# DLRM tower: pairwise bilinear field interactions feeding a three-layer MLP

A Trainium2 kernel in raw Bass, and a series of changes to it. Each change is traced through the code, then its result is given.

`Plan` simulates the engines on the host and fixes every order; the engines then work through its lists for four blocks of 512 samples. Standing units ("F") are summed into `z_ps` by PE "sum" steps, and ACT copies the result into `z_sb`. Moving units ("R", "I") are summed over the embedding dimension by DVE, ACT or Pool into columns of `zb`, which has five 128-column slots; a "zr" step turns one such chunk, and ACT copies it into `z_sb`. `lay_mlp` lays the rows of W1 to match these places, and `layer_1` to `layer_3` run from `z_sb`. Up to the last block's tail all turning steps share the bank `turn_ps`: `turned` counts PE's turning steps, `turn_read` counts ACT's copies of them, and `zb_free` makes a sum wait on `turned` before it reuses a `zb` slot.

## The inputs

The reference program's inputs, by name, type and shape:

~~~text
dense_ctx: float32 [2048, 16]
ids: int32 [2048, 40]
tbl_0: float32 [1000, 64]
tbl_1: float32 [1250, 64]
tbl_2: float32 [1000, 64]
tbl_3: float32 [12500, 64]
tbl_4: float32 [12500, 64]
tbl_5: float32 [1000, 64]
tbl_6: float32 [1000, 64]
tbl_7: float32 [1000, 64]
tbl_8: float32 [12500, 64]
tbl_9: float32 [12500, 64]
tbl_10: float32 [1000, 64]
tbl_11: float32 [125000, 64]
tbl_12: float32 [1250, 64]
tbl_13: float32 [125000, 64]
tbl_14: float32 [1000, 64]
tbl_15: float32 [1250, 64]
tbl_16: float32 [1250, 64]
tbl_17: float32 [1250, 64]
tbl_18: float32 [125000, 64]
tbl_19: float32 [12500, 64]
tbl_20: float32 [1000, 64]
tbl_21: float32 [12500, 64]
tbl_22: float32 [1250, 64]
tbl_23: float32 [1000, 64]
tbl_24: float32 [1000, 64]
tbl_25: float32 [12500, 64]
tbl_26: float32 [1000, 64]
tbl_27: float32 [1000, 64]
tbl_28: float32 [1000, 64]
tbl_29: float32 [12500, 64]
tbl_30: float32 [1000, 64]
tbl_31: float32 [1000, 64]
tbl_32: float32 [1000, 64]
tbl_33: float32 [1000, 64]
tbl_34: float32 [1000, 64]
tbl_35: float32 [1000, 64]
tbl_36: float32 [1000, 64]
tbl_37: float32 [1250, 64]
tbl_38: float32 [1250, 64]
tbl_39: float32 [1000, 64]
W_top1: float32 [796, 512]
b_top1: float32 [512]
W_top2: float32 [512, 256]
b_top2: float32 [256]
W_top3: float32 [256, 1]
L0_rec_W: float32 [780, 64, 64]
~~~

## The kernel

This version passes the check below. Parts that the changes do not touch are left out, as marked.

~~~python
from contextlib import ExitStack
import concourse.bass as bass
import numpy as np
from concourse import mybir
ALU = mybir.AluOpType
ACT = mybir.ActivationFunctionType
AX = mybir.AxisListType
F32 = mybir.dt.float32
I32 = mybir.dt.int32
P = 128
FIELDS, DIM = 40, 64
DUOS = FIELDS // 2
QUADS = DUOS // 4
BLOCK = 512
SUBS = BLOCK // P
NB = 4
H1, H2 = 512, 256
M1, M2 = H1 // P, H2 // P
MOVED = [(0, 4, 4, 4, 7), (0, 4, 4, 7, 12), (0, 4, 4, 7, 12), (0, 4, 4, 7, 12)]
FOLD = 2 * 8
HALF = 2
X_SLOTS = 24
ROW_SLOTS = 12
WF_SLOTS, WR_SLOTS, WI_SLOTS = 4, 2, 2
U_SLOTS = 3
FPROD_SLOTS = 9
RPROD_SLOTS = {'V': 2, 'A': 3, 'P': 2}
HOT = 4
HOT_PARTS = 125
HOT_LOADS = [slice(0, 112), slice(112, 125)]
HOT_FIELDS = [2 * (DUOS - 1 - n) + par for n in range(HOT) for par in range(2)]
TABLE_ROWS = {32: 1000, 33: 1000, 34: 1000, 35: 1000, 36: 1000, 37: 1250, 38: 1250, 39: 1000}
HOT_SPLIT = [TABLE_ROWS[f] // HOT_PARTS for f in HOT_FIELDS]
HOT_AT = [DIM * sum(HOT_SPLIT[:i]) for i in range(len(HOT_SPLIT) + 1)]
HOT_STEPS = [(2 * n + par, c) for n in range(HOT) for c in range(max(HOT_SPLIT[2 * n:2 * n + 2]))
             for par in range(2) if c < HOT_SPLIT[2 * n + par]]
HOT_END = [max(i for i, (h, _) in enumerate(HOT_STEPS) if h // 2 == n) + 1 for n in range(HOT)]
HOT_SLOTS = 14
Z_TILES = 64
STRIPS = 4
Z_HALVES = Z_TILES // (2 * HALF)
DENSE = 16
class Shape:
    def __init__(self, moved):
        self.moved = moved
        self.standing = [("F", n, k) for n in range(DUOS) for k in range(moved[n // 4], n)]
        self.chunks = [(q, k) for q in range(QUADS) for k in range(moved[q])]
        self.moving = [unit for q in range(QUADS) for unit in
                       [("R", c, s) for c, (of, _) in enumerate(self.chunks) if of == q for s in range(SUBS)]
                       + [("I", q, 0)]]
        self.nf, self.nr, self.nc = len(self.standing), len(self.moving), len(self.chunks)
        self.halves, self.tiles = self.nf // HALF, 2 * self.nf
        self.inner_at = sum(moved[:QUADS - 1])
        self.zf = -(-self.tiles // Z_TILES)
        self.r_pairs = self.nc * FOLD + DUOS
        self.zr = -(-self.r_pairs // P)
        self.zk = self.zf + self.zr
        self.dense_chunk, self.dense_row = self.zk - 1, self.r_pairs % P
        assert self.nf % HALF == 0 and 0 < self.dense_row <= P - DENSE
        self.f_last = {n: max(f for f, (_, m, k) in enumerate(self.standing) if n in (m, k)) for n in range(DUOS)}
        self.r_last = {n: max(r for r, (kind, c, _) in enumerate(self.moving) if n in self.stands(kind, c))
                       for n in range(DUOS)}
        self.quad_r = {q: max(r for r, (kind, c, _) in enumerate(self.moving) if self.quad_of(kind, c) == q)
                       for q in range(QUADS)}
        self.until = [1 + max(r for r, (kind, n, _) in enumerate(self.moving)
                              if self.first_column(kind, n) < P * (c + 1)) for c in range(self.zr)]
    def quad_of(self, kind, n):
        return n if kind == "I" else self.chunks[n][0]
    def stands(self, kind, n):
        return list(range(4 * n, 4 * n + 4)) if kind == "I" else [self.chunks[n][1]]
    def first_column(self, kind, n):
        if kind == "I":
            return FOLD * self.inner_at + 4 * n if n < QUADS - 1 else FOLD * (self.nc + 1)
        return FOLD * (n + (n >= self.inner_at))
    def z_rows(self, k):
        if k == self.dense_chunk:
            return self.dense_row + DENSE
        return P if k < self.zf else min(P, self.r_pairs - P * (k - self.zf))
    def tile_pairs(self, f, half):
        _, n, k = self.standing[f]
        i, j = 2 * (DUOS - 1 - n) + half, 2 * (DUOS - 1 - k)
        return (i, j), (i, j + 1)
    def moving_pair(self, c, half, e):
        q, k = self.chunks[c]
        return 2 * (DUOS - 1 - 4 * q - e // 2) + e % 2, 2 * (DUOS - 1 - k) + half
KINDS = sorted(set(MOVED))
SHAPES = [Shape(moved) for moved in MOVED]
KIND_OF = [KINDS.index(moved) for moved in MOVED]
ZK, ZR = max(shape.zk for shape in SHAPES), max(shape.zr for shape in SHAPES)
Z_RING = 9 - ZR
ZB_SLOTS = 5
def starts(counts):
    return [sum(counts[:b]) for b in range(NB + 1)]
F_FROM, R_FROM = starts([shape.nf for shape in SHAPES]), starts([shape.nr for shape in SHAPES])
HALF_FROM, Z_FROM = starts([shape.halves for shape in SHAPES]), starts([shape.zf for shape in SHAPES])
ZR_FROM = starts([shape.zr for shape in SHAPES])
F_CHUNKS = [(b, c) for b in range(NB) for c in range(SHAPES[b].halves)]
R_CHUNKS = [(b, c) for b in range(NB) for c in range(SHAPES[b].nc)]
ZR_CHUNKS = [(b, c) for b in range(NB) for c in range(SHAPES[b].zr)]
KIND_F = [sum(Shape(moved).halves for moved in KINDS[:i]) for i in range(len(KINDS))]
KIND_R = [sum(Shape(moved).nc for moved in KINDS[:i]) for i in range(len(KINDS))]
W1_COLS, W2_COLS = ZK * H1, M1 * H2
def pair_index(i, j):
    return i * (2 * FIELDS - i - 1) // 2 + j - i - 1
def z_place(t):
    k, r = divmod(t, Z_TILES)
    return k, r % STRIPS, 2 * (r // STRIPS)
def inner_pair(n):
    return 2 * (DUOS - 1 - n), 2 * (DUOS - 1 - n) + 1
def lay_standing(w):
    out = []
    for shape in map(Shape, KINDS):
        part = np.zeros((shape.halves, P, HALF, P), np.float32)
        for f in range(shape.nf):
            for half in range(2):
                for par, pair in enumerate(shape.tile_pairs(f, half)):
                    part[f // HALF, half * DIM:(half + 1) * DIM, f % HALF,
                         par * DIM:(par + 1) * DIM] = w[pair_index(*pair)]
        out.append(part.reshape(shape.halves, P, HALF * P))
    return np.concatenate(out)
def lay_moving(w):
    out = []
    for shape in map(Shape, KINDS):
        part = np.zeros((shape.nc, P, 8, DIM), np.float32)
        for c in range(shape.nc):
            for half in range(2):
                for e in range(8):
                    part[c, half * DIM:(half + 1) * DIM, e] = w[pair_index(*shape.moving_pair(c, half, e))].T
        out.append(part.reshape(shape.nc, P, 8 * DIM))
    return np.concatenate(out)
def lay_inner(w):
    out = np.zeros((QUADS, P, 2, DIM), np.float32)
    for q in range(QUADS):
        for a in range(4):
            one = w[pair_index(*inner_pair(4 * q + a))]
            half = a // 2
            out[q, half * DIM:(half + 1) * DIM, a % 2] = one.T if half else one
    return out.reshape(QUADS, P, 2 * DIM)
def lay_mlp(w1, b1, w2, b2, w3):
    out = []
    n_pairs = FIELDS * (FIELDS - 1) // 2
    for shape in map(Shape, KINDS):
        lay1 = np.zeros((P, ZK, H1), np.float32)
        for t in range(shape.tiles):
            k, strip, r = z_place(t)
            for par, pair in enumerate(shape.tile_pairs(t // 2, t % 2)):
                lay1[32 * strip + r + par, k] = w1[pair_index(*pair)]
        for c in range(shape.nc):
            for a in range(FOLD):
                row = shape.first_column("R", c) + a
                lay1[row % P, shape.zf + row // P] = w1[pair_index(*shape.moving_pair(c, a // 8, a % 8))]
        for n in range(DUOS):
            row = shape.first_column("I", n // 4) + n % 4
            lay1[row % P, shape.zf + row // P] = w1[pair_index(*inner_pair(n))]
        lay1[shape.dense_row:shape.dense_row + DENSE, shape.dense_chunk] = w1[n_pairs:]
        lay2 = w2.reshape(M1, P, H2).transpose(1, 0, 2)
        out.append(np.concatenate([lay1.reshape(P, -1), lay2.reshape(P, -1), b1.reshape(M1, P).T,
                                   b2.reshape(M2, P).T, w3.reshape(M2, P).T], axis=1))
    return np.stack(out)
T_UNIT, T_ROUND, T_DUO, T_PASS = 0.858, 0.858, 0.49, 0.858
T_TURN = {"main": {"sum": 0.10, "turn": 0.10}, "sum": {"main": 0.21, "turn": 0.10},
          "turn": {"main": 0.21, "sum": 0.10}}
T_PROD, T_VSUM, T_PART, T_COPY, T_RELU = 1.131, 1.131, 0.48, 0.58, 0.69
T_GATHER, T_ROWS, T_FOLD = 1.25, 2.5, 3.65
T_PACE, T_PACE_FIRST, PACE_OVER, AHEAD_OF = 1.25, 1.6, 6, 1.0
LAG_PE, LAG_DVE, LAG_ACT, LAG_POOL = 0.225, 0.15, 0.09, 0.08
T_FIRST = 4.3
T_INNER = 1.78
T_HOT, T_BUILD, T_TABLE, T_TABLES = 0.423, 0.535, 8.5, 1.6
LEAD, LEAST, ROWS_LEAD = 8, 2, 5
STALL, GAP, SOON = 0.02, 0.2, 0.1
MLP_GAP, MLP_PACE = 5, 20
AHEAD, BEHIND = 0, 4
BACK = 2
SUM_LEAST, SUM_MOST, SUM_WAIT, FOLLOW = 1, 3, 0.2, 0
CHAIN = 0
A_MOST, P_MOST, V_MOST = 2, 2, 1
def tail_of(b):
    return [("l1", b, m) for m in range(M1)] + [("l2", b, m) for m in range(M2)] + [("l3", b, 0)]
def z_before(b, k):
    old = Z_FROM[b] + k - Z_RING
    if old < 0:
        return None
    of = max(a for a in range(NB) if Z_FROM[a] <= old)
    assert of < b or k >= SHAPES[b].zf
    return of if of < b else None
class Plan:
    def __init__(self):
        self.order, self.pool, self.dve, self.act = [], [], [], []
        self.units, self.owner = [], {}
        self.pe_t, self.dve_t, self.act_t, self.pool_t = 0.0, 0.0, 0.0, T_FIRST
        self.prod_at, self.half_at, self.z_at = [], [], []
        self.rsum_at, self.copied, self.arrived, self.turned_at = {}, {}, {}, []
        self.bank_at = 0.0
        self.queue = {e: [] for e in "VAP"}
        self.mine = {e: [] for e in "VAP"}
        self.parts = []
        self.gathered, self.built = 2 * SUBS * HOT, 0
        self.gather_at, self.main_at, self.paced, self.after = [], [], 0, 0
        self.need = 0
        self.f_units, self.r_units = [], []
        self.mode = "main"
        self.steps_at, self.builds_at = [], []
        self.done = {}
    def rows_free(self, v):
        old = v - ROW_SLOTS
        if old < 0:
            return 0.0
        if old >= len(self.turned_at):
            return None
        b, n = divmod(old, DUOS)
        r = R_FROM[b] + SHAPES[b].quad_r[n // 4]
        if r >= len(self.r_units):
            return None
        return max(self.turned_at[old], self.prod_at[self.r_units[r]])
    def run_pool(self, until):
        while self.pool_t < until:
            v, part = divmod(self.gathered, 2 * SUBS)
            free = self.rows_free(v) if v < DUOS * NB else None
            fold = self.queue["P"][0] if self.queue["P"] else None
            fold_at = max(self.pool_t, self.prod_at[fold]) if fold is not None else None
            hurry = v - self.need < ROWS_LEAD
            gather_at = None
            if free is not None:
                gather_at = max(self.pool_t, free)
                if len(self.gather_at) >= PACE_OVER:
                    gather_at = max(gather_at, self.gather_at[-PACE_OVER] + PACE_OVER * T_PACE)
            if gather_at is not None and (fold is None or gather_at <= fold_at and hurry or
                                          gather_at + T_GATHER < fold_at or gather_at <= fold_at):
                if gather_at >= until:
                    return
                if v >= DUOS:
                    while self.after < len(self.main_at) and self.main_at[self.after] <= gather_at - AHEAD_OF:
                        self.after += 1
                self.pool.append(("gather", v, part, self.after if self.after > self.paced else 0))
                self.paced = max(self.paced, self.after)
                self.gather_at.append(gather_at)
                self.pool_t = gather_at + (T_PACE_FIRST if v < DUOS else T_GATHER)
                self.gathered += 1
                if part == 2 * SUBS - 1:
                    self.arrived[v] = self.pool_t + T_ROWS
            elif fold is not None:
                if fold_at >= until:
                    return
# ... lines 245 to 247 left out
    def fold(self):
        u = self.queue["P"].pop(0)
        self.pool.append(("sum", u, 0, 0))
        self.pool_t = max(self.pool_t, self.prod_at[u]) + T_FOLD
        self.rsum_at[u] = self.pool_t + LAG_POOL
    def part(self):
        u, j = self.parts.pop(0)
        self.act.append(("part", u, j))
        self.act_t = max(self.act_t, self.prod_at[u]) + T_PART
        if j + 2 == FOLD:
            self.rsum_at[u] = self.act_t + LAG_ACT
    def run_act(self, until):
        while self.parts and max(self.act_t, self.prod_at[self.parts[0][0]]) < until:
            self.part()
    def do_act(self, what, ready, time):
        self.run_act(ready)
        self.act.append(what)
        self.act_t = max(self.act_t, ready) + time
        return self.act_t + LAG_ACT
    def vsum(self):
        u = self.queue["V"].pop(0)
        self.dve.append(("sum", u))
        self.dve_t = max(self.dve_t, self.prod_at[u] - LAG_DVE) + T_VSUM
        self.rsum_at[u] = self.dve_t + LAG_DVE
    def slot_free(self, e):
# ... lines 273 to 278 left out
        if e == "A":
            n = sum(w <= u for w, _ in self.parts)
            return max(self.act_t, self.prod_at[u]) + n * T_PART
        if e == "P":
            return max(self.pool_t, self.prod_at[u]) + T_FOLD * (1 + self.queue["P"].index(u))
        return self.dve_t + T_VSUM
    def take(self, u, ready):
        b, kind, n, _ = self.units[u]
        if kind != "F":
            first = DUOS * b + 4 * SHAPES[b].quad_of(kind, n)
            ready = max(ready, *(self.arrived[v] for v in range(first, first + 4)))
            e = self.owner[u] = self.owner_of(ready)
        while self.queue["V"] and max(self.dve_t, self.prod_at[self.queue["V"][0]] - LAG_DVE) + GAP <= ready:
            self.vsum()
        if kind != "F":
            mine = self.mine[e]
            if len(mine) >= RPROD_SLOTS[e]:
                old = mine[-RPROD_SLOTS[e]]
                while old not in self.rsum_at:
                    if e == "A":
                        self.part()
# ... lines 300 to 307 left out
            if e == "A":
                self.parts += [(u, j) for j in range(0, FOLD, 2)]
        else:
            f = len(self.f_units)
# ... lines 312 to 317 left out
    def owner_of(self, ready):
        at = max(ready, self.dve_t)
        v = self.gathered // (2 * SUBS)
        idle = self.rows_free(v) is None if v < DUOS * NB else True
        backlog = len(self.parts) * T_PART + max(0.0, self.act_t - at)
        if self.slot_free("A") <= at and backlog <= A_MOST * T_PART * FOLD / 2:
            return "A"
        if self.slot_free("P") <= at and len(self.queue["P"]) < P_MOST and (v - self.need >= ROWS_LEAD or idle):
            return "P"
        return "V"
    def turn_to(self, mode):
        return 0.0 if self.mode == mode else T_TURN[self.mode][mode]
    def duo_ready(self):
        v = len(self.turned_at)
        if v >= DUOS * NB:
            return None
        if v < HOT:
            return T_TABLE + T_TABLES * 2 * v
        if v not in self.arrived:
            return None
        if v >= X_SLOTS:
# ... lines 339 to 368 left out
    def build(self):
        i = self.built
        ready = T_TABLE + T_TABLES * HOT_STEPS[i][0]
        if i >= HOT_SLOTS:
            ready = max(ready, self.steps_at[i - HOT_SLOTS])
        self.dve_t = max(self.dve_t, ready) + T_BUILD
        self.builds_at.append(self.dve_t + LAG_DVE)
        self.built += 1
    def do_back(self, n):
        self.order.append(("back", 0, n))
        self.pe_t = max(self.pe_t + self.turn_to("turn"), self.bank_at, self.copied[n]) + T_DUO
        self.mode = "turn"
        self.arrived[n] = self.bank_at = self.do_act(("copy", ("back", 0, n)), self.pe_t + LAG_PE, T_COPY)
    def next_half(self):
        h = len(self.half_at)
        if h >= HALF_FROM[NB]:
            return None
        b = max(a for a in range(NB) if HALF_FROM[a] <= h)
        return b, h - HALF_FROM[b]
    def half_ready(self, b, h):
        f = F_FROM[b] + HALF * h + HALF - 1
        if f >= len(self.f_units):
            return None
        at = self.prod_at[self.f_units[f]]
        return max(at, self.z_at[-1]) if h % Z_HALVES == 0 and self.z_at else at
    def sums_ready(self, at):
        if self.next_half() is None:
            return 0
        b, h = self.next_half()
        n, stop = 0, min(SHAPES[b].halves, (h // Z_HALVES + 1) * Z_HALVES)
        while h + n < stop:
            ready = self.half_ready(b, h + n)
            if ready is None or ready > at:
                break
            n, at = n + 1, at + T_ROUND
        return n
    def do_sums(self, n):
        b, h = self.next_half()
        self.order.append(("sum", b, h, n))
        t = self.pe_t + self.turn_to("sum")
        for i in range(n):
            t = max(t, self.half_ready(b, h + i)) + T_ROUND
            self.half_at.append(t + LAG_PE)
        self.pe_t, self.mode = t, "sum"
        end = h + n
        if end % Z_HALVES == 0 or end == SHAPES[b].halves:
            k = (end - 1) // Z_HALVES
            ready = self.half_at[-1]
            if z_before(b, k) is not None:
                ready = max(ready, self.done["l1", z_before(b, k), M1 - 1])
            self.z_at.append(self.do_act(("z", b, k), ready, T_COPY))
        return b if end == SHAPES[b].halves else None
    def must_step(self, steps, unit):
        if unit and unit[1] != "F":
            b = unit[0]
            c = ZR_FROM[b] + SHAPES[b].first_column(*unit[1:3]) // P - ZB_SLOTS
            if c >= 0 and ("zr", *ZR_CHUNKS[c]) not in self.done:
                return True
        if self.next_half() is None or not steps or steps[0][0] not in ("zr", "l1"):
            return False
        b, h = self.next_half()
        old = z_before(b, h // Z_HALVES)
        if old is None or ("l1", old, M1 - 1) in self.done or h % Z_HALVES < Z_HALVES - 4:
            return False
        return steps[0][0] == "zr" or self.step_ready(steps[0]) is not None
    def step_ready(self, ev):
        what, b, n = ev
        at = self.bank_at
        if what == "zr":
            if b and ("l1", b - 1, M1 - 1) not in self.done:
                return None
            if len(self.r_units) < R_FROM[b] + SHAPES[b].until[n]:
                return None
            for u in self.r_units[R_FROM[b]:R_FROM[b + 1]]:
                if SHAPES[b].first_column(*self.units[u][1:3]) < P * (n + 1):
                    if u not in self.rsum_at:
                        return None
                    at = max(at, self.rsum_at[u])
        elif what == "l1":
            at = max(at, self.z_at[Z_FROM[b + 1] - 1]) if len(self.z_at) >= Z_FROM[b + 1] else None
        return at
    def do_step(self, ev):
        what, b, n = ev
        self.order.append(ev)
        if what == "zr":
            while self.step_ready(ev) is None:
                late = [u for u in self.r_units if u not in self.rsum_at and self.units[u][0] == b]
                e = self.owner[late[0]]
                if e == "A":
# ... lines 458 to 460 left out
                else:
                    self.fold()
        passes = {"zr": T_DUO / T_PASS, "l1": SHAPES[b].zk, "l2": M1, "l3": M2}[what]
        ready = self.step_ready(ev)
        self.pe_t = max(self.pe_t + self.turn_to("turn"), ready) + T_PASS * passes
        self.mode = "turn"
        self.done[ev] = self.pe_t + LAG_PE
        self.bank_at = self.do_act(("copy", ev), self.done[ev], T_COPY if what in ("zr", "l3") else T_RELU)
    def do_unit(self, unit):
        u, b = len(self.units), unit[0]
        v = DUOS * b + (unit[2] if unit[1] == "F" else SHAPES[b].stands(*unit[1:3])[-1])
        t = max(self.pe_t + self.turn_to("main"), self.copied[v])
        if u >= U_SLOTS:
            at = self.prod_at[u - U_SLOTS]
            if at > t:
                t = at + 0.1
        self.units.append(unit)
        self.order.append(("unit", b, u))
        self.pe_t, self.mode = t + (T_INNER if unit[1] == "I" else T_UNIT), "main"
        self.main_at.append(self.pe_t)
        self.take(u, self.pe_t + LAG_PE)
    def choose(self, b, f, r):
# ... lines 483 to 490 left out
        relaxed = r_known and self.slot_free("A") <= self.pe_t + T_UNIT and len(self.parts) <= 6
        if r_known and (not f_known or due > 0 or due > -AHEAD and relaxed):
            if f_known and due < BEHIND and not relaxed and len(self.queue["V"]) > V_MOST:
                return (b, *shape.standing[f])
            return (b, *shape.moving[r])
        return (b, *shape.standing[f]) if f_known else None
    def run(self):
        steps, step_u, back = [], -MLP_PACE, list(range(HOT))
        for b in range(NB):
            shape, base, f, r = SHAPES[b], DUOS * b, 0, 0
            steps += [("zr", b, c) for c in range(shape.zr)]
            while f < shape.nf or r < shape.nr:
                self.need = base + shape.standing[min(f, shape.nf - 1)][1]
                self.run_pool(self.pe_t)
                self.run_act(self.pe_t)
                u, turned = len(self.units), len(self.turned_at)
                unit = self.choose(b, f, r)
                stall = self.prod_at[u - U_SLOTS] - self.pe_t if u >= U_SLOTS else 0.0
                if unit:
                    v = base + (unit[2] if unit[1] == "F" else shape.stands(*unit[1:3])[-1])
                    stall = max(stall, self.copied[v] - self.pe_t)
                while unit is None and turned not in self.arrived and turned >= HOT:
                    self.run_pool(self.pool_t + 2.0)
                duo_at = self.duo_ready()
                step_at = self.step_ready(steps[0]) if steps and turned > self.need + LEAST else None
                soon = self.pe_t + max(stall, SOON)
                ready = self.sums_ready(self.pe_t + SUM_WAIT)
                wanted = turned < base + DUOS + LEAD and duo_at is not None
                full = len(self.f_units) - FPROD_SLOTS
                if self.must_step(steps, unit):
                    what = "step"
                elif back and turned >= HOT and (stall > STALL or u >= BACK) and self.bank_at <= soon:
                    what = "back"
                elif unit and unit[1] == "F" and full >= 0 and full // HALF >= len(self.half_at):
                    what = "sum"
                elif unit is None:
                    what = "sum" if duo_at is None or ready and duo_at > self.pe_t + 1 else "duo"
                elif wanted and duo_at <= soon and turned <= self.need + LEAST and (
                        stall > STALL or turned <= self.need + 1 and f < shape.nf and
                        base + shape.standing[min(f + 3, shape.nf - 1)][1] >= turned):
                    what = "duo"
                elif step_at is not None and u - step_u >= MLP_PACE and step_at <= soon and (
                        stall > 0 or self.mode != "main"):
                    what = "step"
                elif self.mode == "turn" and FOLLOW and ready >= FOLLOW:
                    what = "sum"
                elif self.mode != "main" and wanted and duo_at <= self.pe_t + 0.15 and turned <= self.need + CHAIN:
                    what = "duo"
                elif stall > STALL and ready >= SUM_LEAST:
                    what = "sum"
                elif stall > STALL and wanted and duo_at <= soon and turned <= self.need + LEAD:
                    what = "duo"
                elif stall > STALL and step_at is not None and step_at <= soon and u - step_u >= MLP_GAP:
                    what = "step"
                else:
                    what = "unit"
                if what == "sum":
                    summed = self.do_sums(min(max(1, ready), SUM_MOST))
                    if summed is not None:
                        at = sum(ev[0] != "zr" or ev[1] <= summed for ev in steps)
                        steps[at:at] = tail_of(summed)
                elif what == "back":
                    self.do_back(back.pop(0))
                elif what == "duo":
                    self.do_duo()
                elif what == "step":
                    ev = steps.pop(0)
                    self.do_step(ev)
                    step_u = u if ev[0] != "zr" else step_u
                else:
                    self.do_unit(unit)
                    if unit[1] == "F":
                        f += 1
                    else:
                        r += 1
        while self.next_half() is not None:
            b, h = self.next_half()
            self.do_sums(min(SHAPES[b].halves, (h // Z_HALVES + 1) * Z_HALVES) - h)
        for ev in steps + tail_of(NB - 1):
            self.do_step(ev)
        while self.parts:
# ... lines 572 to 577 left out
PLAN = Plan().run()
ORDER, POOL, OWNER, ALL = PLAN.order, PLAN.pool, PLAN.owner, PLAN.units
F_UNITS = [u for u, (_, kind, _, _) in enumerate(ALL) if kind == "F"]
R_UNITS = [u for u, (_, kind, _, _) in enumerate(ALL) if kind == "R"]
I_UNITS = [u for u, (_, kind, _, _) in enumerate(ALL) if kind == "I"]
F_AT = {u: f for f, u in enumerate(F_UNITS)}
R_AT = {u: r for r, u in enumerate(R_UNITS)}
I_AT = {u: i for i, u in enumerate(I_UNITS)}
SUMMED = {e: [u for u in range(len(ALL)) if OWNER.get(u) == e] for e in "VAP"}
SUM_AT = {u: i for e in "VAP" for i, u in enumerate(SUMMED[e])}
TURN_AT = {ev: i for i, ev in enumerate(ev for ev in ORDER if ev[0] not in ("unit", "sum"))}
def unit_after(ev):
    return next(n for what, _, n, *_ in ORDER[ORDER.index(ev):] if what == "unit")
W1_AFTER = {unit_after(("l1", b, M1 - 1)): b for b in range(NB - 1) if KIND_OF[b] != KIND_OF[b + 1]}
def last_use(b, n):
    return max(u for u, (c, kind, m, k) in enumerate(ALL)
               if c == b and (n in (m, k) if kind == "F" else n in SHAPES[b].stands(kind, m)))
LAST_USE = {(b, n): last_use(b, n) for b in range(NB) for n in range(DUOS)}
def last_rows_use(b, q):
    return max(u for u, (c, kind, n, _) in enumerate(ALL) if c == b and kind != "F" and SHAPES[b].quad_of(kind, n) == q)
ROWS_USE = {(b, q): last_rows_use(b, q) for b in range(NB) for q in range(QUADS)}
def dlrm_tower(nc, dense_t, ids, first_ids, tables, mlp_w, w_standing, w_moving, w_inner, out):
    first_tail = TURN_AT["l1", NB - 1, 0]
    with ExitStack() as ctx:
        def sb(name, shape, dt=F32):
            return ctx.enter_context(nc.sbuf_tensor(name, shape, dt))
        def psum(name, shape):
            return ctx.enter_context(nc.psum_tensor(name, shape, F32))
        def sem(name):
            return ctx.enter_context(nc.semaphore(name))
# ... lines 608 to 616 left out
        rprod = {e: sb(f"rprod_{e}", [P, RPROD_SLOTS[e], 2, 8 * DIM]) for e in "VAP"}
        zb = sb("zb", [P, ZB_SLOTS, SUBS, P])
        acts = sb("acts", [P, Z_RING + ZR + M1 + M2, BLOCK])
        mlp_sb = sb("mlp_sb", [P, W1_COLS + W2_COLS + M1 + M2 + M2])
        ident = sb("ident", [P, P])
        ones = sb("ones", [P, 62])
        ids_all = sb("ids_all", [P, SUBS * NB, FIELDS], I32)
        row_of = sb("row_of", [P, 2, max(HOT_SPLIT)])
        z_sb = acts[:, 0:Z_RING + ZR, :]
        h1_sb = acts[:, Z_RING + ZR:Z_RING + ZR + M1, :]
        h2_sb = acts[:, Z_RING + ZR + M1:Z_RING + ZR + M1 + M2, :]
        pause = zb[:, ZB_SLOTS - 1, 0:2, :].rearrange("p s c -> p (s c)")
        hot = acts
        hot_ids = [(rows[:, h, :, :].rearrange("p s c -> p (s c)") if h < 4
                    else rprod["P"][:, (h - 4) // 2, (h - 4) % 2, :]) for h in range(2 * HOT)]
        y_row = h1_sb[0:1, 0, :]
        w1_sb = mlp_sb[:, 0:W1_COLS].rearrange("p (k n) -> p k n", k=ZK)
        w2_sb = mlp_sb[:, W1_COLS:W1_COLS + W2_COLS].rearrange("p (k n) -> p k n", k=M1)
        tables_sb = mlp_sb[0:HOT_PARTS, 0:HOT_AT[-1]]
        small = W1_COLS + W2_COLS
        b1_sb = mlp_sb[:, small:small + M1]
        b2_sb = mlp_sb[:, small + M1:small + M1 + M2]
        w3_sb = mlp_sb[:, small + M1 + M2:small + M1 + 2 * M2]
        ids_in = sem("ids_in")
        mlp_in = sem("mlp_in")
# ... lines 642 to 667 left out
        def rows_turn(v):
            return v // ROW_SLOTS + (v % ROW_SLOTS >= HOT)
        def x_slot(b, n):
            return (DUOS * b + n) % X_SLOTS
        def z_slot(b, k):
            zf = SHAPES[b].zf
            return (Z_FROM[b] + k) % Z_RING if k < zf else Z_RING + k - zf
        def zb_chunk(u):
            b, kind, n, _ = ALL[u]
            k, column = divmod(SHAPES[b].first_column(kind, n), P)
            return ZR_FROM[b] + k, column
        def zb_free(engine, u):
            k, _ = zb_chunk(u)
            if k >= ZB_SLOTS:
                engine.wait_ge(turned, TURN_AT["zr", *ZR_CHUNKS[k - ZB_SLOTS]] + 1)
            elif k == ZB_SLOTS - 1:
                engine.wait_ge(paused, 2 * SUBS * (DUOS - HOT))
        def sum_at(u, j):
            _, kind, _, s = ALL[u]
            k, column = zb_chunk(u)
            if kind == "I":
                s, j = j % SUBS, j // SUBS
            return zb[:, k % ZB_SLOTS, s, column + j:column + j + 1]
        def sums_at(u):
            _, kind, _, s = ALL[u]
            k, column = zb_chunk(u)
            if kind == "I":
                return zb[:, k % ZB_SLOTS, :, column:column + 4].rearrange("p s a -> p a s")
            return zb[:, k % ZB_SLOTS, s:s + 1, column:column + FOLD]
        def products_of(u):
            e = OWNER[u]
            return rprod[e][:, SUM_AT[u] % RPROD_SLOTS[e]]
        block = ctx.enter_context(nc.Block())
        @block.sync
        def _(sp):
            sp.dma_start(ids_all[:], ids).then_inc(ids_in, 16)
            def load_standing(c):
                if c >= WF_SLOTS:
                    sp.wait_ge(mains_done, F_UNITS[HALF * (c - WF_SLOTS + 1) - 1] + 1)
                b, of = F_CHUNKS[c]
                sp.dma_start(wf_ring[:, c % WF_SLOTS, :],
                             w_standing[KIND_F[KIND_OF[b]] + of]).then_inc(wf_in[c % WF_SLOTS], 16)
            def load_moving(c):
                if c >= WR_SLOTS:
                    sp.wait_ge(mains_done, R_UNITS[SUBS * (c - WR_SLOTS + 1) - 1] + 1)
                b, of = R_CHUNKS[c]
                sp.dma_start(wr_ring[:, c % WR_SLOTS, :],
                             w_moving[KIND_R[KIND_OF[b]] + of]).then_inc(wr_in[c % WR_SLOTS], 16)
            def load_inner(i):
                if i >= WI_SLOTS:
                    sp.wait_ge(mains_done, I_UNITS[i - WI_SLOTS] + 1)
                sp.dma_start(wi_ring[:, i % WI_SLOTS, :], w_inner[i % QUADS]).then_inc(wi_in[i % WI_SLOTS], 16)
            def load_table(h):
                f, at = HOT_FIELDS[h], HOT_AT[h]
                sp.dma_start(hot_ids[h].bitcast(I32),
                             first_ids[h:h + 1, :].partition_broadcast(P)).then_inc(hot_ids_in[h], 16)
                table = tables[f].rearrange("(p r) d -> p (r d)", p=HOT_PARTS)
                for parts in HOT_LOADS:
                    sp.dma_start(mlp_sb[parts, at:at + DIM * HOT_SPLIT[h]], table[parts, :]).then_inc(hot_in[h], 16)
# ... lines 727 to 736 left out
            for u, (b, kind, _, _) in enumerate(ALL):
# ... lines 738 to 748 left out
                if u in W1_AFTER:
                    old = W1_AFTER[u]
                    sp.wait_ge(turned, TURN_AT["l1", old, M1 - 1] + 1)
                    sp.dma_start(mlp_sb[:, 0:W1_COLS], mlp_w[KIND_OF[old + 1]][:, 0:W1_COLS]).then_inc(mlp_in, 16)
        @block.gpsimd
        def _(pool):
# ... lines 755 to 758 left out
            for i, split in enumerate(sorted(set(HOT_SPLIT))):
                nc.gpsimd.iota(row_of[:, i, 0:split], pattern=[[1, split]], base=0, channel_multiplier=split,
                               allow_small_or_imprecise_dtypes=True).then_inc(rows_known, 1)
            def gather(v, part, after):
                b, n = divmod(v, DUOS)
# ... lines 764 to 806 left out
        def _(pe):
            def bank_for(ev, use):
                if use > first_tail:
                    return u_ps[:, use - first_tail - 1, :]
                if use:
                    pe.wait_ge(turn_read, use)
                return turn_ps
# ... lines 814 to 833 left out
            copied = set()
            def unit(b, u):
                _, kind, n, k = ALL[u]
                of = [n] if kind == "F" else SHAPES[b].stands(kind, n)
# ... lines 838 to 873 left out
            def back(n):
                ev = ("back", 0, n)
                bank = bank_for(ev, TURN_AT[ev])
                pe.wait_ge(turn_read, TURN_AT["duo", 0, n] + 1)
                for s in range(SUBS):
                    op = pe.transpose(bank[:, s * P:(s + 1) * P], x[:, x_slot(0, n), s * P:(s + 1) * P], ident[:])
                op.then_inc(turned, 1)
# ... lines 881 to 908 left out
            def layer_1(b, m):
# ... lines 910 to 912 left out
                if m == 0:
                    pe.wait_ge(mlp_in, 16 * (1 + sum(KIND_OF[a] != KIND_OF[a + 1] for a in range(b))))
                    pe.wait_ge(z_read, Z_FROM[b + 1])
                    pe.wait_ge(turn_read, TURN_AT["zr", b, shape.zr - 1] + 1)
                    pe.wait_ge(dense_in, 16 * (b + 1))
                for k in range(shape.zk):
# ... lines 919 to 922 left out
            def layer_2(b, m):
                ev = ("l2", b, m)
                bank = bank_for(ev, TURN_AT[ev])
                for k in range(M1):
                    if m == 0:
                        pe.wait_ge(turn_read, TURN_AT["l1", b, k] + 1)
                    op = pe.matmul(bank[:, :], w2_sb[:, k, m * P:(m + 1) * P], h1_sb[:, k, :], start=(k == 0),
                                   stop=(k == M1 - 1))
                op.then_inc(turned, 1)
            def layer_3(b):
                ev = ("l3", b, 0)
                bank = bank_for(ev, TURN_AT[ev])
                for k in range(M2):
                    pe.wait_ge(turn_read, TURN_AT["l2", b, k] + 1)
                    op = pe.matmul(bank[0:1, :], w3_sb[:, k:k + 1], h2_sb[:, k, :], start=(k == 0),
                                   stop=(k == M2 - 1))
                op.then_inc(turned, 1)
# ... lines 940 to 959 left out
        def _(dve):
# ... lines 961 to 965 left out
            def build(i):
# ... lines 967 to 969 left out
                if i >= HOT_SLOTS:
# ... lines 971 to 973 left out
                    else:
                        dve.wait_ge(hot_used, old + 1 - sum(end <= old for end in HOT_END))
                split = sorted(set(HOT_SPLIT)).index(HOT_SPLIT[h])
                nc.vector.tensor_scalar(hot[0:HOT_PARTS, i % HOT_SLOTS, :], hot_ids[h][0:HOT_PARTS, :],
# ... lines 978 to 1017 left out
            def sum_over_d(u):
                zb_free(dve, u)
                dve.wait_ge(prods_done, u + 1)
                to = sums_at(u)
                of = products_of(u).rearrange("p h (e d) -> p (h e) d", d=DIM)
                nc.vector.tensor_reduce(to, of.rearrange("p (a s) d -> p a s d", a=to.shape[1]),
                                        AX.X, ALU.add).then_inc(r_sums["V"], 1)
# ... lines 1025 to 1034 left out
        def _(act):
            def bank_of(ev):
                use = TURN_AT[ev]
                act.wait_ge(turned, use + 1)
                return turn_ps if use <= first_tail else u_ps[:, use - first_tail - 1, :]
            def convert_ids(n):
                for h in range(2 * n, 2 * n + 2):
                    act.wait_ge(hot_ids_in[h], 16)
                    nc.scalar.copy(hot_ids[h], hot_ids[h].bitcast(I32)).then_inc(hot_ids_known, 1)
            def load_dense(b):
                row = SHAPES[b].dense_row
                act.dma_start(z_sb[row:row + DENSE, z_slot(b, SHAPES[b].dense_chunk), :],
                              dense_t[:, BLOCK * b:BLOCK * (b + 1)]).then_inc(dense_in, 16)
            def duo(b, n):
                bank = bank_of(("duo", b, n))
                v = DUOS * b + n
                if v >= X_SLOTS:
                    act.wait_ge(prods_done, LAST_USE[divmod(v - X_SLOTS, DUOS)] + 1)
                nc.scalar.copy(x[:, v % X_SLOTS, :], bank[:, :]).then_inc(turn_read, 1)
                if v + 2 < HOT:
                    convert_ids(v + 2)
                if v == HOT - 1:
                    load_dense(0)
            def back(n):
                bank = bank_of(("back", 0, n))
                nc.scalar.copy(rows[:, n, :, :].rearrange("p s c -> p (s c)"), bank[:, :]).then_inc(turn_read, 1)
            def sum_over_d(u, first):
                if first == 0:
                    zb_free(act, u)
                    act.wait_ge(prods_done, u + 1)
                of = products_of(u).rearrange("p h (e d) -> p (h e) d", d=DIM)
                for j in range(first, first + 2):
                    op = nc.scalar.activation(of[:, j, :], of[:, j, :], ACT.Copy,
                                              accum_out=sum_at(u, j))
                if first + 2 == FOLD:
                    op.then_inc(r_sums["A"], 1)
            def move_z(b, k):
                act.wait_ge(sums_done, HALF_FROM[b] + min(Z_HALVES * (k + 1), SHAPES[b].halves))
                old = z_before(b, k)
                if old is not None:
                    act.wait_ge(turned, TURN_AT["l1", old, M1 - 1] + 1)
                nc.scalar.copy(z_sb[:, z_slot(b, k), :], z_ps[:]).then_inc(z_read, 1)
            def move_zr(b, c):
                bank = bank_of(("zr", b, c))
                columns = min(P, SHAPES[b].r_pairs - P * c)
                nc.scalar.copy(z_sb[0:columns, z_slot(b, SHAPES[b].zf + c), :], bank[0:columns, :]).then_inc(turn_read, 1)
            def layer(ev):
                what, b, m = ev
# ... lines 1083 to 1102 left out
            for what, *which in PLAN.act:
# ... lines 1104 to 1107 left out
                else:
# ... lines 1109 to 1115 left out
                    else:
                        layer(ev)
            act.wait_ge(y_out, 16 * NB)
def kernel(**inputs):
    import concourse.bacc as bacc
# ... lines 1121 to 1123 left out
    def dram(name, a):
        arrays[name] = np.ascontiguousarray(a)
        return nc.dram_tensor(name, a.shape, mybir.dt.from_np(arrays[name].dtype), kind="ExternalInput").ap()
# ... lines 1127 to 1138 left out
    out = nc.dram_tensor("out_y", (batch, 1), F32, kind="ExternalOutput").ap()
# ... lines 1140 to 1143 left out
~~~

## The check

Each version is built for the chip and then run in the instruction-level simulator with its race detector on. The run must end, and the outputs must be finite and agree with the reference within bounds. A version can fail by a data race (a PSUM bank conflict among them), a semaphore race, a deadlock, NaN or inf, wrong values, a read of memory that it has not written, or a refusal by the build. The simulator fills memory that was never written with NaN and refuses most reads of bytes that still belong to an earlier tile.

## Change 1, to the kernel above

~~~diff
--- before.py
+++ after.py
@@ -16,7 +16,7 @@
 NB = 4
 H1, H2 = 512, 256
 M1, M2 = H1 // P, H2 // P
-MOVED = [(0, 4, 4, 4, 7), (0, 4, 4, 7, 12), (0, 4, 4, 7, 12), (0, 4, 4, 7, 12)]
+MOVED = [(0, 4, 3, 4, 6), (0, 4, 5, 5, 12), (0, 4, 5, 5, 12), (0, 4, 5, 5, 12)]
 FOLD = 2 * 8
 HALF = 2
 X_SLOTS = 24
@@ -69,9 +69,7 @@
     def stands(self, kind, n):
         return list(range(4 * n, 4 * n + 4)) if kind == "I" else [self.chunks[n][1]]
     def first_column(self, kind, n):
-        if kind == "I":
-            return FOLD * self.inner_at + 4 * n if n < QUADS - 1 else FOLD * (self.nc + 1)
-        return FOLD * (n + (n >= self.inner_at))
+        return FOLD * self.nc + 4 * n if kind == "I" else FOLD * n
     def z_rows(self, k):
         if k == self.dense_chunk:
             return self.dense_row + DENSE
@@ -162,19 +160,19 @@
           "turn": {"main": 0.21, "sum": 0.10}}
 T_PROD, T_VSUM, T_PART, T_COPY, T_RELU = 1.131, 1.131, 0.48, 0.58, 0.69
 T_GATHER, T_ROWS, T_FOLD = 1.25, 2.5, 3.65
-T_PACE, T_PACE_FIRST, PACE_OVER, AHEAD_OF = 1.25, 1.6, 6, 1.0
+T_PACE, T_PACE_FIRST, PACE_OVER, AHEAD_OF = 1.6, 1.6, 6, 1.0
 LAG_PE, LAG_DVE, LAG_ACT, LAG_POOL = 0.225, 0.15, 0.09, 0.08
 T_FIRST = 4.3
 T_INNER = 1.78
 T_HOT, T_BUILD, T_TABLE, T_TABLES = 0.423, 0.535, 8.5, 1.6
-LEAD, LEAST, ROWS_LEAD = 8, 2, 5
-STALL, GAP, SOON = 0.02, 0.2, 0.1
+LEAD, LEAST, ROWS_LEAD = 8, 1, 7
+STALL, GAP, SOON = 0.05, 0.2, 0.3
 MLP_GAP, MLP_PACE = 5, 20
-AHEAD, BEHIND = 0, 4
+AHEAD, BEHIND = 2, 25
 BACK = 2
-SUM_LEAST, SUM_MOST, SUM_WAIT, FOLLOW = 1, 3, 0.2, 0
+SUM_LEAST, SUM_MOST, SUM_WAIT, FOLLOW = 1, 2, 0.0, 0
 CHAIN = 0
-A_MOST, P_MOST, V_MOST = 2, 2, 1
+A_MOST, P_MOST, V_MOST = 2, 2, 2
 def tail_of(b):
     return [("l1", b, m) for m in range(M1)] + [("l2", b, m) for m in range(M2)] + [("l3", b, 0)]
 def z_before(b, k):
~~~

This change gives the blocks new `MOVED` splits, puts all inner-pair columns behind the moving columns, and retunes the planner's constants. Two things are to be checked: whether `must_step` can bring the "zr" step that `zb_free` awaits on `turned` into `ORDER` ahead of a block's first inner unit, and whether `lay_mlp`, `dense_row` and `until` all follow the new columns.

`nc` becomes 17 for block 0 and 26 for the others, so inner columns start at 272 (chunk 2) and 416 (chunk 3). The first inner units of blocks 1, 2 and 3 have k = 6, 10 and 14, and `zb_free` awaits `("zr", 0, 1)`, `("zr", 1, 2)` and `("zr", 2, 2)`. `must_step` computes the same k minus `ZB_SLOTS` and returns True until that step is in `self.done`, so `run` pops `steps` before it takes the unit. The earlier block's moving units are all issued by then, and once block b's halves are summed, which the `full` test forces before block b + 2, `steps` holds `tail_of(b)` ahead of block b + 1's "zr" entries, which meets the "l1" test in `step_ready`. `do_step` appends ACT's copy before the unit's parts exist, so this wait closes no circle; `must_step` reads none of the retuned constants.

`lay_mlp` calls `first_column` in both loops: moving rows 0–271 or 0–415, inner rows 272–291 or 416–435. `r_pairs` is 292 or 436, so `dense_row` is 36 or 52, directly behind the last inner row. `until` also reads `first_column`, and its last entry covers all 73 or 109 moving units. `nf` is 122 or 86, both even.

Verdict: it passes the check.

Result: the version passed the check.

## Change 2, on top of change 1

~~~diff
--- before.py
+++ after.py
@@ -69,7 +69,9 @@
     def stands(self, kind, n):
         return list(range(4 * n, 4 * n + 4)) if kind == "I" else [self.chunks[n][1]]
     def first_column(self, kind, n):
-        return FOLD * self.nc + 4 * n if kind == "I" else FOLD * n
+        if kind == "I":
+            return FOLD * self.inner_at + 4 * n if n < QUADS - 1 else FOLD * (self.nc + 1)
+        return FOLD * (n + (n >= self.inner_at))
     def z_rows(self, k):
         if k == self.dense_chunk:
             return self.dense_row + DENSE
@@ -145,7 +147,7 @@
                 lay1[32 * strip + r + par, k] = w1[pair_index(*pair)]
         for c in range(shape.nc):
             for a in range(FOLD):
-                row = shape.first_column("R", c) + a
+                row = FOLD * c + a
                 lay1[row % P, shape.zf + row // P] = w1[pair_index(*shape.moving_pair(c, a // 8, a % 8))]
         for n in range(DUOS):
             row = shape.first_column("I", n // 4) + n % 4
~~~

This change returns the inner columns of all quads but the last to `inner_at` in `first_column`, and has `lay_mlp` compute moving rows as `FOLD * c + a`. Two things are to be checked: whether the inner units' `zb` slots are free under the `turned` and `paused` waits of `zb_free`, and whether the `lay1` rows of chunks from `inner_at` onward match their `zb` columns.

With `nc` = 26 and `inner_at` = 14, the inner columns of quads 0–3 are 224–239, in chunk 1. In block 1 that gives k = 4, where `zb_free` waits for `paused` at 2 * 4 * 16 = 128. In blocks 2 and 3, k is 8 and 12, and the waits name `("zr", 1, 0)` and `("zr", 2, 0)`. The last quad, at column 432, has k = 6, 10 and 14. `must_step` computes k minus `ZB_SLOTS` from the same `first_column`, so each awaited step precedes its unit in `ORDER`. Block 1's inner columns wait for `paused` in the kernel above too, so the slots are in order.

`first_column` puts chunk 14 at column 240 and chunk 25 at 416. `lay_mlp` writes chunk 14 at row 224 and chunk 25 at row 400. The inner loop then overwrites rows 224–239, so chunk 14's weights are gone. Column 240 holds chunk 14's sums but meets chunk 15's weights, each later chunk is shifted alike, and rows 416–431 stay zero. In block 0 (`inner_at` = 11) chunk 11 sits at column 192 and is written at row 176. `layer_1` contracts twelve chunks wrongly in blocks 1–3 and six in block 0, which gives wrong outputs.

Verdict: it gives wrong values.

Result: the version gave wrong values.

~~~text
output 0 (2048, 1): relative error 6.738e-02 (under 2e-2 is asked for); farthest at (1216, 0): -0.006412003189325333 for 0.01631275564432144
~~~

## Change 3, to the kernel above

~~~diff
--- before.py
+++ after.py
@@ -69,9 +69,7 @@
     def stands(self, kind, n):
         return list(range(4 * n, 4 * n + 4)) if kind == "I" else [self.chunks[n][1]]
     def first_column(self, kind, n):
-        if kind == "I":
-            return FOLD * self.inner_at + 4 * n if n < QUADS - 1 else FOLD * (self.nc + 1)
-        return FOLD * (n + (n >= self.inner_at))
+        return FOLD * self.nc + 4 * n if kind == "I" else FOLD * n
     def z_rows(self, k):
         if k == self.dense_chunk:
             return self.dense_row + DENSE
@@ -147,7 +145,7 @@
                 lay1[32 * strip + r + par, k] = w1[pair_index(*pair)]
         for c in range(shape.nc):
             for a in range(FOLD):
-                row = shape.first_column("R", c) + a
+                row = FOLD * c + a
                 lay1[row % P, shape.zf + row // P] = w1[pair_index(*shape.moving_pair(c, a // 8, a % 8))]
         for n in range(DUOS):
             row = shape.first_column("I", n // 4) + n % 4
~~~

This change places all inner-pair columns after the moving columns in `first_column` and writes the moving rows of `lay_mlp` as `FOLD * c + a`. Two things are to be checked: whether the rows of `lay1` agree with the `zb` columns for both kinds of pair, and whether `must_step` orders the "zr" step awaited in `zb_free` before the early inner units that reuse its slot.

`first_column` returns `FOLD * n` for a moving chunk, and `lay_mlp` writes `FOLD * c + a`: rows 0–303 for `nc` = 19, 0–431 for `nc` = 27. Inner pairs use `first_column("I", n // 4) + n % 4` in `lay_mlp`, and `sum_at` and `sums_at` start from the same column: 304–323 or 432–451. The ranges are disjoint and end at `r_pairs`, 324 or 452, where `dense_row` = 68 begins the dense rows.

Column 432 is in chunk 3, so the first inner units of blocks 1, 2 and 3 have k = 6, 10 and 14. `zb_free` awaits `("zr", 0, 1)`, `("zr", 1, 2)` and `("zr", 2, 2)`. `must_step` takes k minus `ZB_SLOTS` for the same unit and answers True while that step is missing from `self.done`; `run` then pops `steps` instead of taking the unit. The loop over b has issued all the previous block's moving units, so `do_step` can finish the step's sums, and `steps` holds any "l1" that it needs ahead of it. PE thus has the step before the unit, and `do_step` appends ACT's copy ahead of the unit's sum. Up to that step, PE needs no copy that stands behind a sum awaiting it.

Verdict: it passes the check.

Result: the version passed the check.
